# A change to a kernel

A Trainium2 kernel in raw Bass. Each change is traced through the code before it is run; then its result is given, and at the end why.

## The inputs

The reference program's inputs, by name, type and shape:

~~~text
L0_attn_x: float32 [8, 512, 256]
L0_attn_qkv_w: float32 [768, 256]
L0_attn_qkv_b: float32 [768]
L0_attn_w1w: float32 [64, 256]
L0_attn_w2w: float32 [64, 256]
L0_attn_r1w: float32 [64, 256]
L0_attn_r2w: float32 [64, 256]
L0_attn_memv_w: float32 [256, 256]
L0_attn_memv_b: float32 [256]
L0_attn_memg_w: float32 [16, 256]
L0_attn_memg_b: float32 [16]
L0_attn_mem_scale: float32 [16]
L0_attn_iter_mix: float32 []
L0_attn_out_w: float32 [256, 256]
L0_attn_out_b: float32 [256]
L0_attn_decay_logits: float32 [16]
L0_ffn_w1: float32 [4, 256, 1024]
L0_ffn_b1: float32 [4, 1024]
L0_ffn_w2: float32 [4, 1024, 256]
L0_ffn_b2: float32 [4, 256]
L0_ffn_wr: float32 [256, 4]
L0_ffn_br: float32 [4]
~~~

## The kernel

This version passes the check below. Parts that the changes do not touch are left out, as marked.

~~~python
from contextlib import ExitStack
import numpy as np
import concourse.bass as bass
from concourse import mybir
F32, F16, BF16, I32 = mybir.dt.float32, mybir.dt.float16, mybir.dt.bfloat16, mybir.dt.int32
ACT = mybir.ActivationFunctionType
ALU = mybir.AluOpType
AX = mybir.AxisListType
P = 128
B, T, D, H = 8, 512, 256, 16
DH = D // H
KC = D // P
C = T // P
NP2 = H // 2
NL = 6
W_SCALE = 64.0
# ... lines 17 to 20 left out
COL_END = 1296
LN_EPS = 1e-5
RSQRT_SEED = float(0x5F3759DF)
E, F = 4, 1024
N = B * T
HC = F // P
ROWS = 256
# ... lines 28 to 30 left out
ROW = D + 4
BLOCKS = N // P
GROUPS = [(0, 8), (8, 16), (16, 24), (24, 28), (28, BLOCKS)]
CHUNK = 1024
RAW_B = range(4, 10)
CHUNKS = 4
def stages_of_a_step():
    shorter = {
# ... lines 39 to 51 stand in the diff
        13: [],
    }
    maxima = {1: 3, 2: 5, 3: 6, 4: 2, 5: 3, 6: 6, 7: 5, 8: 5, 9: 3, 10: 2}
    order, piece, top = [], 0, 0
    for n in range(14):
        scores = [("scores", piece + q) for q in range((4, 4, 2)[n % 3] if n < 12 else 0)]
        piece += len(scores)
# ... lines 59 to 64 left out
        lists = [x for x in (scores, tops, shorter[n], values) if x]
# ... lines 66 to 69 left out
    for h in range(H):
        order.insert(order.index(("maxima", h + 22)) + 1, ("flip", h))
# ... lines 72 to 89 stand in the diff
        self.k, self.a, self.b = k, a, b
    def __add__(self, m):
# ... lines 92 to 101 left out
class Counter:
# ... lines 103 to 125 left out
    def stand(self, i):
        if isinstance(i, Count):
            self.eng.nop(nofuse=True)
def attention_and_ffn(nc, x_tok, x_tr, w_proj, qk_bias, v_bias, mem_bias, gate_bias, mem_scale, iter_mix, decay_logits, w_out,
                      out_bias, w_route, b_route, w_1, b_1, w_2, b_2, out):
    ctx = ExitStack()
    with ctx:
        sb = lambda name, shape, dt: ctx.enter_context(nc.sbuf_tensor(name, shape, dt))
        ps = lambda name: ctx.enter_context(nc.psum_tensor(name, [P, 512], F32))
        sem = lambda name: ctx.enter_context(nc.semaphore(name))
# ... lines 136 to 158 left out
        decay_t, at = carve(arena_a, at, (H, 2 * P), F32)
        mv_even, at = carve(arena_a, at, (C, D), F32)
        probs, after_probs = carve(arena_b, 0, (10, T), F32)
        w_stage, _ = carve(arena_b, 0, (KC, COL_END), F32)
        w_hi, at = carve(arena_b, after_probs, (KC, COL_END), F16)
        w_lo, at = carve(arena_b, at, (KC, COL_END), F16)
        x_f, at = carve(arena_b, at, (KC, T), F32)
# ... lines 166 to 169 left out
        qk_parts, at = carve(arena_b, at, (4, 2, T), F16)
        v_aug, at = carve(arena_b, at, (C, H, 32), F32)
        w_ffn, _ = carve(arena_a, 0, (E * CHUNKS * 2 * CHUNK,), F16)
        w_by_expert = w_ffn.rearrange("p (e w) -> p e w", e=E)
        w_raw, _ = carve(arena_a, 2 * 4 * CHUNK, (E * CHUNKS, CHUNK), F32)
# ... lines 175 to 178 left out
        at = 0
# ... lines 180 to 186 left out
        g_32, at = carve(arena_b, at, (4, ROWS), F32)
        base, at = carve(arena_b, at, (E, D), F32)
        c_all, at = carve(arena_b, at, (E, D), F32)
        assert at <= after_raw
        b2_all, at = carve(arena_b, after_raw, (E, D), F32)
        tau, at = carve(arena_b, at, (TABLE,), F32)
        over, at = carve(arena_b, at, (TABLE,), F32)
        in_expert, at = carve(arena_b, at, (TABLE,), F32)
        tokens_of, at = carve(arena_b, at, (TABLE,), F32)
        rows_to, at = carve(arena_b, at, (TABLE,), F32)
        past, at = carve(arena_b, at, (E - 1, TABLE,), F32)
        tab_f, at = carve(arena_b, at, (3, TABLE,), F32)
        tab_i, at = carve(arena_b, at, (2, TABLE,), I32)
        b1_now, at = carve(arena_b, at, (2, HC,), F32)
        gate_now, at = carve(arena_b, at, (2, 2,), F32)
        gate_part, at = carve(arena_b, at, (3, 2,), F32)
        token_now, at = carve(arena_b, at, (2, 2,), I32)
        c_sum, at = carve(arena_b, at, (D,), F32)
        bst_f, at = carve(arena_b, at, (BLOCKS, 6), F32)
        mean_var_f, at = carve(arena_b, at, (BLOCKS, 2), F32)
        rs_f, at = carve(arena_b, at, (4, BLOCKS), F32)
        shift_f, at = carve(arena_b, at, (BLOCKS,), F32)
        n_tok, at = carve(arena_b, at, (E,), I32)
        n_int, at = carve(arena_b, at, (E,), I32)
        starts, at = carve(arena_b, at, (E + 1,), F32)
        assert at <= 59552
        fin, at = carve(arena_a, 0, (BLOCKS, D), F32)
        ident = sb("ident", [P, P], F32)
        ident_b = sb("ident_b", [P, P], BF16)
        mask_st = sb("mask_st", [P, P], BF16)
        before = sb("before", [P, P], BF16)
# ... lines 218 to 220 left out
        mem_b = sb("mem_b", [P, D], F32)
# ... lines 222 to 224 left out
        out_b = sb("out_b", [P, D], F32)
# ... lines 226 to 239 left out
        res_of = [sb(f"res{n}", [P, C, ROW], F32) for n in range(2)]
# ... lines 241 to 267 left out
        mean_var = sb("mean_var", [P, C, 2], F32)
        rs = sb("rs", [P, 4, C], F32)
# ... lines 270 to 296 left out
        flip_ready, flip_done = map(sem, ("flip_ready", "flip_done"))
        small_in, w_in, w_rest_in, const_in, act_const, w_hi_done, dve_const, decay_set, decay_chain, tab_out, tab_in, rows_init = map(sem, (
            "small_in", "w_in", "w_rest_in", "const_in", "act_const", "w_hi_done", "dve_const", "decay_set", "decay_chain", "tab_out", "tab_in", "rows_init"))
        ident_set, masks_set, zeroed, route_set, fill_set, fill_out = map(sem, (
            "ident_set", "masks_set", "zeroed", "route_set", "fill_set", "fill_out"))
        x_in, xhi_done, xlo_done = map(sem, ("x_in", "xhi_done", "xlo_done"))
        qk_ready, qk_hi, qk_lo = map(sem, ("qk_ready", "qk_hi", "qk_lo"))
# ... lines 304 to 310 stand in the diff
            "pool_chain", "dve_chain_n", "dve_chain_m", "dve_chain_t", "dve_chain_o", "dve_chain_g", "dve_chain_s"))
        sq_done, ninv_done, outer_done, cs_ready, cs_read, memarg_done, memexp_done = map(sem, (
            "sq_done", "ninv_done", "outer_done", "cs_ready", "cs_read", "memarg_done", "memexp_done"))
        ot_ready, ot_read, z_done, zt_ready, zt_done, op_ready, y_done = map(sem, (
# ... lines 315 to 320 stand in the diff
            "rank_in", "rank_ready", "rank_read", "gate_arg", "gate_exp", "routed", "scattered", "lg_chain"))
        slot_done, key_const = map(sem, ("slot_done", "key_const"))
        raw_in = [sem(f"raw_in{m}") for m in range(2 * E)]
        whi_done, wlo_done, ffn_const, table_done = map(sem, ("whi_done", "wlo_done", "ffn_const", "table_done"))
        gb_done, gb_hi_done, gb_lo_done, c_ready, c_read, base_done = map(sem, (
            "gb_done", "gb_hi_done", "gb_lo_done", "c_ready", "c_read", "base_done"))
        rows_x_in = [sem(f"rows_x_in{n}") for n in range(2)]
        xt_ready, xt_hi_s, xt_lo_s, row_info, u_ready, gelu_done, ghi_done, hid_done = map(sem, (
            "xt_ready", "xt_hi_s", "xt_lo_s", "row_info", "u_ready", "gelu_done", "ghi_done", "hid_done"))
        y_ready, y_read, yg_done, added, b1_set, f_chain = map(sem, ("y_ready", "y_read", "yg_done", "added", "b1_set", "f_chain"))
        fin_in = [sem(f"fin_in{n}") for n in range(len(GROUPS))]
        fin_stats, fin_chain, fin_done, fin_done_pool, out_s = map(sem, ("fin_stats", "fin_chain", "fin_done", "fin_done_pool", "out_s"))
# ... lines 333 to 336 left out
        N_TABLES = 2 * (T - 1).bit_length()
        block = ctx.enter_context(nc.Block())
        stages = stages_of_a_step()
# ... lines 340 to 346 stand in the diff
            for stage, n in stages:
                if parts.get(stage, c) and stage in mine:
                    mine[stage](n)
        def schedule(eng, step):
            step(0, 0, True, False, False)
            step(1, 1, True, True, False)
            with eng.Fori(0, (B - 4) // 2) as k:
                step(Count(k, 2, 2), 0, True, True, True)
                step(Count(k, 2, 3), 1, True, True, True)
            step(B - 2, 0, True, True, True)
            step(B - 1, 1, True, True, True)
            step(B, 0, False, True, True)
            step(B + 1, 1, False, False, True)
# ... lines 360 to 373 left out
        def half(t):
            return t // 2 if isinstance(t, int) else Count(t.k, t.a // 2, t.b // 2)
# ... lines 376 to 378 left out
        def later(i, n):
            return (i if isinstance(i, int) else i.b) >= n
# ... lines 381 to 383 left out
        def _(sp):
# ... lines 385 to 454 left out
            def step(i, par, ab, c, t):
# ... lines 456 to 474 left out
                if t:
                    b = i - 2
                    sp.wait_ge(x1_done, n_of(4 * b + 4))
                    sp.dma_start(sums[bass.ds(value(b * T), T), :].rearrange("(c p) d -> p c d", p=P), res_of[par][:, :, 0:D]).then_inc(x1_out_s, 16)
                if ab and before_end(i, 1):
                    rows_to_dram(i + 1)
                    if not later(i, 1):
                        const_row_of_keys(1)
                    rows_from_dram(i + 1, 1 - par, 0)
                if isinstance(i, int) and i == B:
                    sp.wait_ge(cs_ready, 6 * B)
# ... lines 486 to 492 left out
                        rows_from_dram(i + 1, 1 - par, 1)
                if ab:
                    if t:
                        sp.wait_ge(x1_out_s, n_of(16 * (i - 1)))
                        sp.wait_ge(x1t_ready, n_of(4 * (i - 1)))
                        sp.wait_ge(scattered, n_of(128 * (i - 1)))
                        n_of.stand(i)
                    load_residual(i, par)
            sp.wait_ge(xlo_done, 1)
            load_x(1)
            rows_to_dram(0)
            sp.wait_ge(rows_init, 64)
            const_row_of_keys(0)
            for m in range(2):
                rows_from_dram(0, 0, m)
            schedule(sp, step)
            sp.wait_ge(scattered, 128 * B)
            sp.wait_ge(fill_out, 16 * (E + 1))
            sp.wait_ge(table_done, 2)
            def load_rows(t, par):
                first = sp.value_load(tab_i[0:1, 1, bass.ds(value(t), 1)], min_val=0, max_val=E * REGION - ROWS)
                sp.dma_start(rows_x[par], slots[bass.ds(first, ROWS), :].rearrange("(r p) d -> p r d", p=P)).then_inc(rows_x_in[par], 16)
# ... lines 515 to 535 left out
        def _(pool):
# ... lines 537 to 540 left out
            pool.affine_select(out=ident[:, :], in_=ident[:, :], compare_op=ALU.not_equal, fill=1.0, base=0,
                               pattern=[[-1, P]], channel_multiplier=1).then_inc(ident_set, 1)
# ... lines 543 to 553 left out
            pool.affine_select(out=mask_st[:, :], in_=mask_st[:, :], compare_op=ALU.is_ge, fill=NEG, base=0,
                               pattern=[[1, P]], channel_multiplier=-1).then_inc(masks_set, 1)
            pool.memset(k_st[1][:, :, :, :].bitcast(F32), 0.0).then_inc(zeroed, 1)
            def powers_of_decays():
                pool.wait_ge(decay_set, 2)
                n, done = 1, 0
# ... lines 560 to 570 left out
            def later_constants():
# ... lines 572 to 579 left out
                pool.iota(lane[:, :], [[P, C]], base=0, channel_multiplier=1, allow_small_or_imprecise_dtypes=True).then_inc(route_set, 1)
# ... lines 581 to 583 left out
                pool.affine_select(out=flip, in_=flip, compare_op=ALU.not_equal, fill=1.0, base=1 - P,
                                   pattern=[[1, P]], channel_multiplier=1).then_inc(route_set, 1)
                pool.memset(v_aug[:, :, :, DH:DH + 1], 1.0).then_inc(route_set, 1)
                pool.memset(fillers[:, :, D + 3:D + 4], -1.0).then_inc(fill_set, 1)
                pool.tensor_scalar(fillers[:, :, D:D + 1], lane[:, 0:2].unsqueeze(2), float(N), None, ALU.add).then_inc(fill_set, 1)
                pool.affine_select(out=before[:, :], in_=before[:, :], compare_op=ALU.is_ge, fill=0.0, base=-1,
                                   pattern=[[1, P]], channel_multiplier=-1).then_inc(route_set, 1)
                pool.tensor_copy(first_free[:, :], first_slot[:, :]).then_inc(route_set, 1)
                pool.tensor_copy(token[:, :], lane[:, :]).then_inc(route_set, 1)
            def step(i, par, ab, c, t):
# ... lines 594 to 600 left out
                def before_it(n):
                    pool.wait_ge(pool_chain, n_of(N_LINK * b + (2 + n)))
# ... lines 603 to 620 stand in the diff
                        if later(i, 2):
                            pool.wait_ge(memarg_done, n_of(b))
                    if n < 6:
# ... lines 624 to 626 left out
                        pool.tensor_tensor(dst[:, :, at:at + m], two[:, :, first + 1:4],
                                           one[:, :, first:first + 1].broadcast_to([P, nl, m]), ALU.mult).then_inc(pool_chain, 1)
                    elif n == 6:
                        before_it(6)
                        pool.tensor_tensor(ln, ta, tb, ALU.subtract).then_inc(pool_chain, 1)
                    elif n == 7:
# ... lines 633 to 637 left out
                def own(n):
# ... lines 639 to 644 left out
                    elif n < 5:
                        if n == 1:
                            before_it(9)
                            if later(i, 2):
                                pool.wait_ge(cs_ready, n_of(6 * b))
                        pool.tensor_tensor(outer[:, :, n - 1, :].rearrange("p h (a e) -> p h a e", a=NL),
                                           by_line(lines)[:, :, n - 1, :].unsqueeze(3).broadcast_to([P, H, NL, NL]),
                                           by_line(t2)[:, :, n - 1, :].unsqueeze(2).broadcast_to([P, H, NL, NL]), ALU.mult).then_inc(pool_chain, 1)
                    else:
                        dst, source, add = ((C, C - 1, 0), (C + 1, C, 1))[(n - 5) // 2]
                        before_it(8 + n)
                        if n % 2:
                            pool.tensor_tensor(outer[:, :, dst, :], outer[:, :, source, :],
                                               delta[:, :].unsqueeze(2).broadcast_to([P, H, NL * NL]), ALU.mult).then_inc(pool_chain, 1)
# ... lines 659 to 681 stand in the diff
            later_constants()
            schedule(pool, step)
            def tile(t, par, up, down):
                if down:
                    for m in range(2):
                        pool.wait_ge(yg_done, n_of(2 * (t - 1) + m + 1))
                        if m == 0 and later(t, 2):
                            pool.wait_ge(added, n_of(32 * (t - 1)))
                        n_of.stand(t)
                        pool.indirect_dma_start(sums, bass.IndirectOffsetOnAxis(ap=token_now[:, 1 - par, m:m + 1], axis=0),
                                                y_out[1 - par][:, m, :], None, compute_op=ALU.add).then_inc(added, 16)
            pool.wait_ge(x1_out_s, 16 * B)
# ... lines 694 to 696 left out
                for n in of_pool(range(first, end)):
                    pool.tensor_scalar(fin[:, n, :], fin[:, n, :], rs_f[:, 1, n:n + 1], shift_f[:, n:n + 1], ALU.mult, ALU.add).then_inc(fin_done_pool, 1)
# ... lines 699 to 704 stand in the diff
            def split_x(a, par):
                act.wait_ge(x_in, n_of(16 * a + 16))
# ... lines 707 to 709 left out
            act.activation(w_hi[:, :, 0:COL_VM], w_stage[:, :, 0:COL_VM], ACT.Copy, scale=W_SCALE).then_inc(w_hi_done, 1)
            def weights(n):
# ... lines 712 to 715 left out
                if n == 6:
                    act.wait_ge(st_ready, 40 * B)
                act.activation(w_ffn[:, 2 * CHUNK * n:2 * CHUNK * n + CHUNK], raw_chunks(n)[:, 0, :], ACT.Copy, scale=W_SCALE).then_inc(whi_done, 1)
            def queries(a, m):
# ... lines 720 to 723 left out
            def step(i, par, ab, c, t):
                def split_next(_):
                    if later(i, 1):
                        act.wait_ge(ln_ready, n_of(4 * i))
                    split_x(i + 1, 1 - par)
                def values_in(n):
                    b = i - 1
                    act.wait_ge(vm_ready, n_of(4 * b + n + 1))
                    if n == 0 and not later(i, 2):
                        act.wait_ge(route_set, 21)
                    if n == 0 and later(i, 2):
                        act.wait_ge(pv_done, n_of(12 * b))
                    act.activation(v_aug[:, n, :, 0:DH], ms_ps[0][:, 0:D].rearrange("p (h d) -> p h d", d=DH), ACT.Copy,
                                   scale=1.0 / W_SCALE).then_inc(v_done, 1)
                    act.activation(mv_of[1 - par][:, n, :], ms_ps[0][:, D:2 * D], ACT.Copy, scale=1.0 / W_SCALE).then_inc(mv_done, 1)
                res = res_of[par]
                def normalise(n):
# ... lines 741 to 746 stand in the diff
                def z_rows(n):
                    b = i - 2
                    act.wait_ge(zt_ready, n_of(4 * b + n + 1))
                    act.activation(z_t[:, n, :, :], ms_ps[n % 2][:, 0:D].rearrange("p (k t) -> p k t", k=KC), ACT.Copy).then_inc(zt_done, 1)
                def x1_rows(n):
# ... lines 752 to 754 left out
                def lines_out(n):
                    b = i - 1
                    if n == 0 and later(i, 2):
# ... lines 758 to 762 left out
                    act.activation(pts[:, :, :, place_of(n), :], bank[:, 0:256].rearrange("p (a h d) -> p a h d", a=4, d=4), ACT.Copy,
                                   scale=1.0 / W_SCALE).then_inc(ln_done, 1)
                def exps(piece):
                    b, g, q = i - 1, piece // 10, piece % 10
                    cls = min(q // 4, 2)
                    n = 3 * g + cls
                    act.wait_ge(st_ready, n_of(40 * b + piece + 1))
                    if q % 4 == 0 and (n >= 3 or later(i, 2)):
                        act.wait_ge(pv_done, n_of(12 * b + n - 2))
                    act.activation(probs[:, q, :], st_ps[piece % 2][:, :], ACT.Exp, scale=SCORE_SCALE).then_inc(exp_done, 1)
                def o_out(n):
# ... lines 774 to 776 left out
                    act.wait_ge(pv_done, n_of(12 * b + n + 1))
                    if g == 0 and later(i, 2):
                        act.wait_ge(ot_ready, n_of(4 * b))
                    act.activation(o_t[:, g, :], pv_ps[:, :], ACT.Copy).then_inc(o_evac, 1)
                def gate_exps(_):
                    act.wait_ge(gate_arg, n_of(i - 1))
                    act.activation(gk[:, 1, :], gk[:, 0, :], ACT.Exp).then_inc(gate_exp, 1)
                def maxima_rows(_):
                    for p in range(2):
                        act.wait_ge(mt_ready, n_of(2 * i + p + 1))
                        if p == 0 and later(i, 1):
                            act.wait_ge(mrow_in, n_of(32 * i))
                        act.activation(max_row[:, p, :], sm_ps[1 + p][0:32, 0:P], ACT.Copy, scale=-1.0 / M_SCALE).then_inc(mrow_done, 1)
# ... lines 790 to 796 stand in the diff
            act.wait_ge(w_rest_in, 16)
            act.activation(w_hi[:, :, COL_VM:], w_stage[:, :, COL_VM:], ACT.Copy, scale=W_SCALE).then_inc(w_hi_done, 1)
            act.wait_ge(dve_const, 3)
            for m in range(4):
# ... lines 801 to 806 stand in the diff
            act.activation(gelu_warm[:, :], gb[:, 0:1], ACT.Gelu)
            def rows_high(t, par):
                act.wait_ge(xt_ready, n_of(t + 1))
                if later(t, 2):
                    act.wait_ge(u_ready, n_of(HC * (t - 1)))
                act.activation(xt_hi[par], ms_ps[0][:, :].rearrange("p (k t) -> p k t", k=KC), ACT.Copy).then_inc(xt_hi_s, 1)
            def tile(t, par, up, down):
                if up:
                    act.wait_ge(b1_set, n_of(t + 1))
                    for hc in range(HC):
                        act.wait_ge(u_ready, n_of(HC * t + hc + 1))
                        if hc >= 4 or later(t, 1):
                            act.wait_ge(hid_done, n_of(HC * t + hc - 3))
                        act.activation(g_32[:, hc % 4, :], u_bank(hc)[:, 0:ROWS], ACT.Gelu, bias=b1_now[:, par, hc:hc + 1],
                                       scale=1.0 / W_SCALE).then_inc(gelu_done, 1)
# ... lines 822 to 825 left out
            for g, (first, end) in enumerate(GROUPS):
                act.wait_ge(fin_chain, 14 * (g + 1))
                for n in of_act(range(first, end)):
                    act.activation(fin[:, n, :], fin[:, n, :], ACT.Identity, bias=shift_f[:, n:n + 1], scale=rs_f[:, 1, n:n + 1]).then_inc(fin_done, 1)
        @block.tensor
        def _(pe):
# ... lines 832 to 834 left out
            def queries_and_keys(a, par, m, out):
                for kc in range(KC):
                    for n, (xs, ws) in enumerate(((x_hi, w_hi), (x_hi, w_lo), (x_lo, w_hi))):
                        last = pe.matmul(out[:, :], ws[:, kc, COL_QK + m * P:COL_QK + (m + 1) * P], xs[par][:, kc, 2:],
                                         start=kc == 0 and n == 0, stop=kc == KC - 1 and n == 2)
                last.then_inc(qk_ready, 1)
            def step(i, par, ab, c, t):
# ... lines 842 to 849 left out
                def project(out, b_par, cols, n_cols, shift, start):
                    for kc in range(KC):
                        for n, (xs, ws) in enumerate(((x_hi, w_hi), (x_hi, w_lo), (x_lo, w_hi))):
                            last = pe.matmul(out, xs[b_par][:, kc, shift:shift + P], ws[:, kc, cols:cols + n_cols],
# ... lines 854 to 859 left out
                def values_in(n):
# ... lines 861 to 863 left out
                def lines_in(n):
# ... lines 865 to 867 left out
                    last = project(out[:, 64:272], 1 - par, COL_LN, 208, 2 + n * P, False)
                    last.then_inc(ln_ready, 1)
                def scores(piece):
                    b, g, q = i - 1, piece // 10, piece % 10
                    ks, qs = k_st[1 - par], q_st[1 - par]
                    if piece == 0:
                        pe.wait_ge(mrow_in, n_of(32 * b + 32))
                        if not later(i, 2):
                            pe.wait_ge(flip_done, H)
                    if piece >= 2 or later(i, 2):
                        pe.wait_ge(exp_done, n_of(40 * b + piece - 1))
# ... lines 879 to 881 left out
                    elif q < 8:
                        blocks = [(4 * g + q - 4, 1, 0), (4 * g + q - 4, 3, 3 * P)]
                    else:
# ... lines 885 to 896 stand in the diff
                            pe.wait_ge(bias_done, 1)
                    if cls == 0 and (g >= 1 or later(i, 2)):
                        pe.wait_ge(o_evac, n_of(4 * b + g))
                    out = pv_ps
                    for s, at in (((0, 0),), ((1, 0), (3, 3 * P)), ((2, 0),))[cls]:
                        for hl in range(4):
                            slot, col = (hl, 0) if cls == 0 else (4 + hl, at) if cls == 1 else (8 + hl // 2, 2 * P * (hl % 2))
                            width = T - s * P
                            last = pe.matmul(out[32 * hl:32 * hl + 32, s * P:T], v_aug[:, s, 4 * g + hl, :], probs[:, slot, col:col + width],
                                             start=cls == 0, stop=cls == 2, skip_group_check=True)
                    last.then_inc(pv_done, 1)
                def maxima(piece):
                    ks, qs, j = k_st[par], q_st[par], piece // 5
# ... lines 910 to 923 left out
                    for m, (p, tile, at) in enumerate(maxima_blocks[piece % 5]):
                        width = (tile + 1) * P
# ... lines 926 to 929 left out
                    else:
                        both = out[:, 2 * P:4 * P].rearrange("p (m s) -> p m s", m=2) if piece % 5 < 4 else \
# ... lines 932 to 944 left out
                def memory(q):
# ... lines 946 to 950 left out
                    for hl, h in enumerate(range(3 * q, min(3 * q + 3, H))):
                        pe.matmul(out[:, hl * size:(hl + 1) * size], decay_t[:, h, 0:P], outer[:, h, 0:C, :].rearrange("p c e -> p (c e)"),
                                  start=hl == 0, stop=False, skip_group_check=True)
                        last = pe.matmul(out[:, hl * size:(hl + 1) * size - NL * NL], decay_t[:, h, P:2 * P],
                                         outer[:, h, C - 1:C + 2, :].rearrange("p c e -> p (c e)"), start=False, stop=True, skip_group_check=True)
                    last.then_inc(cs_ready, 1)
                def o_to_tokens(n):
# ... lines 958 to 961 left out
                    for g in range(4):
                        last = pe.transpose(out[:, g * P:(g + 1) * P], o_t[:, g, n * P:(n + 1) * P], ident[:, :])
                    last.then_inc(ot_ready, 1)
                def z_to_rows(n):
# ... lines 966 to 968 left out
                    for kc in range(KC):
                        last = pe.transpose(out[:, kc * P:(kc + 1) * P], zs[:, n, kc * P:(kc + 1) * P], ident[:, :])
                    last.then_inc(zt_ready, 1)
                def output_projection(n):
# ... lines 973 to 975 left out
                    for kc in range(KC):
                        last = pe.matmul(out[:, 0:D], z_t[:, n, kc, :], w_o[:, kc, :], start=kc == 0, stop=kc == KC - 1)
# ... lines 978 to 1037 left out
            def tile(t, par, up, down):
# ... lines 1039 to 1049 left out
                def second_layer(hc):
# ... lines 1051 to 1054 left out
                    for m in range(2):
                        for n, (gs, lo) in enumerate(((g_hi, 0), (g_hi, 1), (g_lo, 0))):
                            last = pe.matmul(y_ps[1 - par][:, m * D:(m + 1) * D], gs[1 - par][:, hc, m * P:(m + 1) * P],
# ... lines 1058 to 1083 left out
        def _(dve):
# ... lines 1085 to 1112 left out
            def deviation(mean_var, rs, k):
                var, y, h, u = (rs[:, n, :] for n in range(4))
                if k == 0:
                    return dve.tensor_scalar(var, mean_var[:, :, 1], LN_EPS, None, ALU.add)
                if k == 1:
                    return dve.tensor_scalar(h.bitcast(I32), var.bitcast(I32), 1, None, ALU.arith_shift_right)
                if k == 2:
                    return dve.tensor_scalar(y.bitcast(I32), h.bitcast(I32), -1.0, RSQRT_SEED, ALU.mult, ALU.add)
                if k == 3:
                    return dve.tensor_scalar(var, var, -0.5, None, ALU.mult)
                if k % 3 == 1:
                    return dve.tensor_tensor(u, y, y, ALU.mult)
                if k % 3 == 2:
                    return dve.tensor_tensor(h, u, var, ALU.mult)
                return dve.scalar_tensor_tensor(y, h, 1.5, y, ALU.add, ALU.mult)
            def weights(n):
# ... lines 1129 to 1132 left out
            def queries(a, m):
                dve.wait_ge(qk_hi, n_of(4 * a + m + 1))
                dve.scalar_tensor_tensor(qk_parts[:, m, 1, :], ms_ps[m % 2][:, :], qk_b[:, m:m + 1], qk_parts[:, m, 0, :],
# ... lines 1136 to 1142 stand in the diff
                    ins.then_inc(dve_chain_t, 1)
                def t_wait():
# ... lines 1145 to 1152 stand in the diff
                    b = i - 2
                    if part == 0:
                        for n in range(C):
                            dve.wait_ge(y_done, n_of(4 * b + n + 1))
                            t_chain(dve.bn_stats(bst[:, n, :], res[:, n, 0:D]))
                        for n in range(C):
                            dve.wait_ge(dve_chain_t, n_of(NT * b + n + 1))
# ... lines 1160 to 1169 stand in the diff
                NR = 19
                rl = [0]
                def r_chain(ins):
                    rl[0] += 1
                    ins.then_inc(lg_chain, 1)
                def r_wait():
                    dve.wait_ge(lg_chain, n_of(NR * (i - 2) + rl[0]))
                def choose(_):
                    b = i - 2
                    dve.wait_ge(lg_ready, n_of(b + 1))
                    dve.tensor_tensor(lg[:, :, :], ms_ps[0][:, 0:C * E].rearrange("p (n e) -> p n e", e=E),
                                      b_r[:, :].unsqueeze(1).broadcast_to([P, C, E]), ALU.add).then_inc(lg_done, 1)
                    dve.wait_ge(lg_done, n_of(b + 1))
                    for e in range(E - 1):
                        one = lg[:, :, e:e + 1].broadcast_to([P, C, E - 1 - e])
# ... lines 1185 to 1189 left out
                    dve.tensor_scalar(taken[:, :, :], place[:, :, :], 2.0, None, ALU.is_lt).then_inc(rank_in, 1)
# ... lines 1191 to 1203 left out
                def place_rows(_):
# ... lines 1205 to 1218 left out
                    dve.wait_ge(rank_read, n_of(2 * b + 2))
                    r_chain(dve.tensor_tensor(picked[:, :, :, :], chosen[:, :, :, :], slot_f[:, :, :].unsqueeze(1).broadcast_to([P, 2, C, E]), ALU.mult))
                    r_wait()
                    dve.tensor_reduce(slot_k[:, :, :], picked[:, :, :, :], AX.X, ALU.add).then_inc(slot_done, 1)
                    dve.wait_ge(slot_done, n_of(b + 1))
                    dve.tensor_copy(slot_i[:, par, :, :], slot_k[:, :, :]).then_inc(routed, 1)
                    assert rl[0] == NR, rl
                def maxima(piece):
                    dve.wait_ge(sm_ready, n_of(40 * i + piece + 1))
                    dve.tensor_reduce(maxes_of_blocks[:, piece // 5, piece % 5, :], sm_ps[piece % 3][:, :].rearrange("p (m s) -> p m s", s=P),
                                      AX.X, ALU.max).then_inc(sm_read, 1)
                def maxima_of_rows(_):
                    dve.wait_ge(sm_read, n_of(40 * i + 40))
                    if later(i, 1):
                        dve.wait_ge(mt_ready, n_of(2 * i))
                    by_tile = maxes[:, :].rearrange("p (a j n) -> p a j n", a=2, n=C)
                    by_piece = maxes_of_blocks[:, :, :, :].rearrange("p j q m -> p q j m")
                    halves = maxes_of_blocks[:, :, 4, :].rearrange("p j (a m) -> p a j m", a=2)
# ... lines 1237 to 1243 stand in the diff
                    dve.wait_ge(sq_done, n_of(b + 1))
                    if not later(i, 2):
                        dve.wait_ge(tab_in, 16 * N_TAB_IN)
                    dve.tensor_reduce(n2[:, :, :].rearrange("p a l -> p (a l)"), t1[:, :, :, :].rearrange("p a l d -> p (a l) d"), AX.X, ALU.add).then_inc(dve_chain_n, 1)
# ... lines 1248 to 1260 left out
                def memory(q):
# ... lines 1262 to 1272 left out
                def memory_scores(b):
# ... lines 1274 to 1293 left out
                    s_chain(dve.tensor_tensor(sg[:, 0, :].rearrange("p (h c) -> p h c", c=C), s12[:, 0, :].rearrange("p (h c) -> p h c", c=C),
                                              mem_s[:, :].unsqueeze(2).broadcast_to([P, H, C]), ALU.mult))
                    dve.wait_ge(ln_done, n_of(4 * b + 4))
                    s_chain(dve.tensor_tensor(sg[:, 1, :].rearrange("p (h c) -> p c h", c=C), gate_raw[:, :, :],
                                              gate_b[:, :].unsqueeze(1).broadcast_to([P, C, H]), ALU.add))
                    s_wait()
                    dve.tensor_scalar(sg[:, :, :], sg[:, :, :], -85.0, None, ALU.max).then_inc(memarg_done, 1)
                def o_out(n):
# ... lines 1302 to 1306 left out
                    dve.tensor_tensor(zs[:, n, :].rearrange("p (h d) -> p h d", d=DH), ot[:, :, 0:DH],
                                      rec[:, n, :].unsqueeze(2).broadcast_to([P, H, DH]), ALU.mult).then_inc(ot_read, 1)
                def z(n):
# ... lines 1310 to 1316 stand in the diff
                    b, links = i - 2, [0]
                    def g_link(ins):
# ... lines 1319 to 1325 left out
                    g_link(dve.tensor_reduce(gated[:, :], sg2[:, 0, :].rearrange("p (h c) -> p c h", c=C), AX.X, ALU.add))
                    g_link(dve.tensor_scalar(gated[:, :], gated[:, :], 1.0 / H, None, ALU.mult))
                    assert links[0] == NG
                run({"first_weights": weights, "weights": weights, "queries": lambda m: queries(i + 1, m), "projection": residual,
                     "layernorm": layernorm_1, "logits": choose, "rank": place_rows, "norms": norms, "maxima": maxima, "maxima_rows": maxima_of_rows, "memory": memory,
# ... lines 1331 to 1337 left out
            dve.tensor_tensor(out_b[:, :], out_b[:, :], pv_ps[:, 0:D], ALU.add).then_inc(bias_done, 1)
# ... lines 1339 to 1525 left out
~~~

## The check

Each version is built for the chip and then run in the instruction-level simulator with its race detector on. The run must end, and the outputs must be finite and agree with the reference within bounds. A version can fail by a data race, a semaphore race, a deadlock, NaN or inf, wrong values, a read of memory that it has not written, or a refusal by the build. The simulator fills memory that was never written with NaN and refuses most reads of bytes that still belong to an earlier tile.

## Change 1, to the kernel above

~~~diff
--- before.py
+++ after.py
@@ -39,13 +39,13 @@
         0: [("o_tokens", 0), ("o_tokens", 1), ("o_tokens", 2), ("memory_scores", 0), ("o_tokens", 3), ("values_in", 0)],
         1: [("memory_gates", 0), ("values_in", 1), ("lines_in", 0), ("values_in", 2), ("lines_in", 1), ("values_in", 3), ("z", 0), ("z", 1), ("lines_in", 2)],
         2: [("z", 2), ("lines_in", 3), ("z", 3), ("weights", 6), ("weights", 7), ("split", 0), ("z_rows", 0), ("z_rows", 1), ("z_rows", 2)],
-        3: [("z_rows", 3), ("weights", 8), ("projection", 0), ("projection", 1), ("weights", 9), ("projection", 2), ("projection", 3), ("nothing", 0), ("layernorm", 0), ("weights", 10)],
-        4: [("queries", 0), ("layernorm", 1), ("queries", 1), ("layernorm", 2), ("norms", 0), ("queries", 2), ("layernorm", 3)],
-        5: [("layernorm", 4), ("queries", 3), ("layernorm", 5), ("layernorm", 6), ("layernorm", 7), ("weights", 11), ("weights", 12), ("nothing", 1)],
-        6: [("first_weights", 0), ("normalise", 0), ("normalise", 1), ("normalise", 2), ("x1_rows", 0), ("x1_rows", 1), ("first_weights", 1), ("normalise", 3)],
-        7: [("x1_rows", 2), ("x1_rows", 3), ("first_weights", 2), ("weights", 13)],
-        8: [("logits", 0), ("memory", 0), ("memory", 1), ("first_weights", 3)],
-        9: [("gates", 0), ("rank", 0), ("weights", 14), ("weights", 15), ("nothing", 2), ("nothing", 3), ("memory", 2), ("memory", 3)],
+        3: [("z_rows", 3), ("weights", 8), ("projection", 0), ("projection", 1), ("weights", 9), ("projection", 2), ("projection", 3), ("nothing", 0), ("layernorm", 0), ("layernorm", 1), ("weights", 10)],
+        4: [("queries", 0), ("seed", 0), ("queries", 1), ("layernorm", 2), ("norms", 0), ("queries", 2), ("layernorm", 3)],
+        5: [("normalise", 0), ("queries", 3), ("normalise", 1), ("normalise", 2), ("x1_rows", 0), ("normalise", 3), ("x1_rows", 1), ("weights", 11), ("weights", 12), ("nothing", 1)],
+        6: [("first_weights", 0), ("x1_rows", 2), ("x1_rows", 3), ("first_weights", 1), ("logits", 0)],
+        7: [("first_weights", 2), ("gates", 0), ("weights", 13)],
+        8: [("rank", 0), ("memory", 0), ("memory", 1), ("first_weights", 3)],
+        9: [("weights", 14), ("weights", 15), ("nothing", 2), ("nothing", 3), ("memory", 2), ("memory", 3)],
         10: [("first_weights", 4), ("memory", 4), ("first_weights", 5), ("maxima_rows", 0)],
         11: [("memory", 5)],
         12: [("last_memory_scores", 0)],
@@ -72,18 +72,17 @@
     def after(stage, *more):
         at = order.index(stage) + 1
         order[at:at] = more
-    for n in range(12):
-        last = (4, 8, 10)[n % 3] + 10 * (n // 3) - 1
-        after(("scores", last), ("mask", n))
     after(("lines_in", 3), ("exterior", 0), ("exterior", 1))
     for n in range(2, 9):
         after(("scores", 8 + n), ("exterior", n))
-    after(("mask", 4), ("own", 0))
+    after(("scores", 17), ("own", 0))
     for n in range(1, 9):
         after(("scores", 18 + n), ("own", n))
-    after(("mask", 9), ("value_bias", 0))
-    after(("mask", 10), ("row_bias", 0))
-    after(("mask", 11), *(("scatter", n) for n in range(2 * C)))
+    for n in range(C):
+        after(("scores", 27 + n), ("value_bias", n))
+        after(("scores", 36 + n), ("row_bias", n))
+    for n in range(2 * C):
+        after(("scores", 32 + n), ("scatter", n))
     return order
 class Count:
     def __init__(self, k, a, b):
@@ -304,7 +303,7 @@
         rows_in = [sem(f"rows_in{m}") for m in range(2)]
         rows_out = [sem(f"rows_out{m}") for m in range(4)]
         sm_ready, mt_ready, sm_read, maxes_done, mrow_done, mrow_in = map(sem, ("sm_ready", "mt_ready", "sm_read", "maxes_done", "mrow_done", "mrow_in"))
-        st_ready, exp_done, masked, pv_done, o_evac = map(sem, ("st_ready", "exp_done", "masked", "pv_done", "o_evac"))
+        st_ready, exp_done, pv_done, o_evac = map(sem, ("st_ready", "exp_done", "pv_done", "o_evac"))
         vm_ready, v_done, mv_done, ln_ready, ln_done = map(sem, (
             "vm_ready", "v_done", "mv_done", "ln_ready", "ln_done"))
         pool_chain, dve_chain_n, dve_chain_m, dve_chain_t, dve_chain_o, dve_chain_g, dve_chain_s = map(sem, (
@@ -315,6 +314,7 @@
             "ot_ready", "ot_read", "z_done", "zt_ready", "zt_done", "op_ready", "y_done"))
         res_in = [sem(f"res_in{n}") for n in range(2)]
         bias_ready, bias_done, mvb_done, norm_ready = map(sem, ("bias_ready", "bias_done", "mvb_done", "norm_ready"))
+        var_done, seed_log, seed_done = map(sem, ("var_done", "seed_log", "seed_done"))
         res_done, x1_done, x1_out_s, x1t_ready, x1t_done, lg_ready, lg_done = map(sem, (
             "res_done", "x1_done", "x1_out_s", "x1t_ready", "x1t_done", "lg_ready", "lg_done"))
         rank_in, rank_ready, rank_read, gate_arg, gate_exp, routed, scattered, lg_chain = map(sem, (
@@ -340,7 +340,7 @@
         def run(mine, i, ab, c, t):
             at = i if isinstance(i, int) else None
             parts = {"maxima": ab, "maxima_rows": ab, "queries": ab and at != B - 1, "split": ab and at != B - 1, "flip": at == 0, "first_weights": at == B, "weights": at == B + 1, "nothing": at == B + 1}
-            for stage in ("o_tokens", "memory_gates", "z", "z_rows", "projection", "layernorm", "normalise", "x1_rows", "logits", "gates", "rank"):
+            for stage in ("o_tokens", "memory_gates", "z", "z_rows", "projection", "layernorm", "seed", "normalise", "x1_rows", "logits", "gates", "rank"):
                 parts[stage] = t
             parts["scatter"] = t
             parts["memory_scores"], parts["last_memory_scores"] = t and at != B + 1, at == B
@@ -603,18 +603,6 @@
                 def split_next(_):
                     if later(i, 1):
                         split_x(i + 1, 1 - par)
-                def mask(n):
-                    g, cls = n // 3, n % 3
-                    pool.wait_ge(exp_done, n_of(40 * b + 10 * g + (4, 8, 10)[cls]))
-                    n_of.stand(i)
-                    if cls < 2:
-                        diagonals = [probs[:, 4 * cls:4 * cls + 4, at:at + P] for at in ((0,), (0, 3 * P))[cls]]
-                    else:
-                        diagonals = [probs[:, 8:10, :].rearrange("p q (m t) -> p (q m) t", m=2)[:, :, 0:P]]
-                    for diagonal in diagonals:
-                        last = pool.affine_select(out=diagonal, in_=diagonal, compare_op=ALU.is_ge, fill=0.0, base=0,
-                                                  pattern=[[0, 4], [1, P]], channel_multiplier=-1)
-                    last.then_inc(masked, 1)
                 def exterior(n):
                     if n == 0:
                         pool.wait_ge(ln_done, n_of(4 * b + 4))
@@ -659,23 +647,25 @@
                         else:
                             pool.tensor_tensor(outer[:, :, dst, :], outer[:, :, dst, :], outer[:, :, add, :],
                                                ALU.add).then_inc(pool_chain if n == 6 else outer_done, 1)
-                def value_bias(_):
-                    pool.wait_ge(mv_done, n_of(4 * b + 4))
+                def value_bias(n):
+                    if n == 0:
+                        pool.wait_ge(mv_done, n_of(4 * b + 4))
                     mv = mv_of[1 - par]
-                    pool.tensor_tensor(mv[:, :, :], mv[:, :, :], mem_b[:, :].unsqueeze(1).broadcast_to([P, C, D]), ALU.add).then_inc(mvb_done, 1)
-                def row_bias(_):
-                    if not later(i, 2):
-                        pool.wait_ge(bias_done, 1)
-                    pool.wait_ge(res_in[1 - par], n_of(16 * half(b) + 16))
+                    pool.tensor_tensor(mv[:, n, :], mv[:, n, :], mem_b[:, :], ALU.add).then_inc(mvb_done, 1)
+                def row_bias(n):
+                    if n == 0:
+                        if not later(i, 2):
+                            pool.wait_ge(bias_done, 1)
+                        pool.wait_ge(res_in[1 - par], n_of(16 * half(b) + 16))
                     res = res_of[1 - par]
-                    pool.tensor_tensor(res[:, :, 0:D], res[:, :, 0:D], out_b[:, :].unsqueeze(1).broadcast_to([P, C, D]), ALU.add).then_inc(res_done, 1)
+                    pool.tensor_tensor(res[:, n, 0:D], res[:, n, 0:D], out_b[:, :], ALU.add).then_inc(res_done, 1)
                 def scatter(n):
                     if n == 0:
                         pool.wait_ge(routed, n_of(i - 1))
                         n_of.stand(i)
                     pool.indirect_dma_start(slots, bass.IndirectOffsetOnAxis(ap=slot_i[:, par, n // C, n % C:n % C + 1], axis=0),
                                             res_of[par][:, n % C, :], None).then_inc(scattered, 16)
-                run({"split": split_next, "mask": mask, "exterior": exterior, "own": own, "value_bias": value_bias, "row_bias": row_bias,
+                run({"split": split_next, "exterior": exterior, "own": own, "value_bias": value_bias, "row_bias": row_bias,
                      "scatter": scatter}, i, ab, c, t)
             powers_of_decays()
             split_x(1, 1)
@@ -699,6 +689,7 @@
         @block.scalar
         def _(act):
             n_of = Counter(act)
+            act.preload_act_table_set("natural_log_exp_and_others")
             act.wait_ge(small_in, 32)
             act.activation(h_tmp[:, 1:2], h_tmp[:, 0:1], ACT.Exp, scale=-1.0).then_inc(act_const, 1)
             act.activation(alpha[:, 1:2], alpha[:, 0:1], ACT.Exp, scale=-1.0).then_inc(act_const, 1)
@@ -741,6 +732,11 @@
                     if n == 0:
                         act.wait_ge(norm_ready, n_of(i - 1))
                     act.activation(res[:, n, 0:D], res[:, n, 0:D], ACT.Identity, bias=shift[:, n:n + 1], scale=rs[:, 1, n:n + 1]).then_inc(x1_done, 1)
+                def seed(_):
+                    act.wait_ge(var_done, n_of(i - 1))
+                    act.activation(rs[:, 2, :], rs[:, 0, :], ACT.Ln).then_inc(seed_log, 1)
+                    act.wait_ge(seed_log, n_of(i - 1))
+                    act.activation(rs[:, 1, :], rs[:, 2, :], ACT.Exp, scale=-0.5).then_inc(seed_done, 1)
                 def flip_out(h):
                     act.wait_ge(flip_ready, h + 1)
                     act.activation(decay_t[:, h, :], st_ps[h % 2][:, 0:2 * P], ACT.Copy).then_inc(flip_done, 1)
@@ -790,7 +786,7 @@
                 def memory_gates(_):
                     act.wait_ge(memarg_done, n_of(i - 1))
                     act.activation(sg2[:, :, :], sg[:, :, :], ACT.Exp, scale=-1.0).then_inc(memexp_done, 1)
-                run({"first_weights": weights, "weights": weights, "split": split_next, "values_in": values_in, "normalise": normalise,
+                run({"first_weights": weights, "weights": weights, "split": split_next, "values_in": values_in, "seed": seed, "normalise": normalise,
                      "queries": lambda m: queries(i + 1, m), "flip": flip_out, "z_rows": z_rows, "x1_rows": x1_rows, "lines_in": lines_out,
                      "scores": exps, "values": o_out, "gates": gate_exps, "maxima_rows": maxima_rows,
                      "memory_gates": memory_gates}, i, ab, c, t)
@@ -801,6 +797,7 @@
                 queries(0, m)
             act.wait_ge(const_in, 16 * N_CONST_IN)
             act.activation(gb[:, :], b1_all[:, :, :].rearrange("p e c -> p (e c)"), ACT.Gelu).then_inc(gb_done, 1)
+            act.preload_act_table_set("natural_log_exp_and_others")
             act.wait_ge(gb_done, 1)
             act.activation(gb_hi[:, :], gb[:, :], ACT.Copy).then_inc(gb_hi_done, 1)
             schedule(act, step)
@@ -885,12 +882,17 @@
                         blocks = [(4 * g + 2 * q - 16, 2, 0), (4 * g + 2 * q - 15, 2, 2 * P)]
                     for m, (h, s, at) in enumerate(blocks):
                         width = T - s * P
-                        last = pe.matmul(out[:, at:at + width], ks[:, h % 2, h // 2, s * P:(s + 1) * P], qs[:, h // 2, s * P:T],
-                                         start=m == 0, stop=True, skip_group_check=True)
-                    last.then_inc(st_ready, 1)
+                        pe.matmul(out[:, at:at + width], ks[:, h % 2, h // 2, s * P:(s + 1) * P], qs[:, h // 2, s * P:T],
+                                  start=m == 0, stop=False, skip_group_check=True)
+                    if q < 4:
+                        pe.matmul(out[:, 0:P], ident_b[:, :], mask_st[:, :], start=False, stop=True, skip_group_check=True).then_inc(st_ready, 1)
+                    else:
+                        both = out[:, :].rearrange("p (m t) -> p m t", t=P)[:, 0:4:3 if q < 8 else 2, :]
+                        pe.matmul(both, ident_b[:, :], mask_st[:, :].unsqueeze(1).broadcast_to([P, 2, P]),
+                                  start=False, stop=True, skip_group_check=True).then_inc(st_ready, 1)
                 def values(n):
                     b, g, cls = i - 1, n // 3, n % 3
-                    pe.wait_ge(masked, n_of(12 * b + n + 1))
+                    pe.wait_ge(exp_done, n_of(40 * b + 10 * g + (4, 8, 10)[cls]))
                     if n == 0:
                         pe.wait_ge(v_done, n_of(4 * b + 4))
                         if not later(i, 2):
@@ -1136,7 +1138,7 @@
                                          ALU.add, ALU.subtract).then_inc(qk_lo, 1)
             def step(i, par, ab, c, t):
                 res = res_of[par]
-                NT = 2 * C + 4 + 9
+                NT = 2 * C + 3
                 tl = [0]
                 def t_chain(ins):
                     tl[0] += 1
@@ -1145,8 +1147,7 @@
                     dve.wait_ge(dve_chain_t, n_of(NT * (i - 2) + tl[0]))
                 def residual(n):
                     b = i - 2
-                    if n == 0:
-                        dve.wait_ge(res_done, n_of(b + 1))
+                    dve.wait_ge(res_done, n_of(4 * b + n + 1))
                     dve.wait_ge(op_ready, n_of(4 * b + n + 1))
                     dve.tensor_tensor(res[:, n, 0:D], ms_ps[n % 2][:, 0:D], res[:, n, 0:D], ALU.add).then_inc(y_done, 1)
                 def layernorm_1(part):
@@ -1160,10 +1161,18 @@
                             n_of.stand(b)
                             t_chain(dve.bn_aggr(mean_var[:, n, :], bst[:, n, :]))
                         return
-                    for k in range(2 * part - 2, min(2 * part, 13)):
+                    var, y, h, u = (rs[:, n, :] for n in range(4))
+                    if part == 1:
                         t_wait()
-                        t_chain(deviation(mean_var, rs, k))
-                    if part == 7:
+                        dve.tensor_scalar(var, mean_var[:, :, 1], LN_EPS, None, ALU.add).then_inc(var_done, 1)
+                    elif part == 2:
+                        dve.wait_ge(seed_done, n_of(i - 1))
+                        t_chain(dve.tensor_tensor(u, y, y, ALU.mult))
+                        t_wait()
+                        t_chain(dve.scalar_tensor_tensor(h, u, -0.5, var, ALU.mult, ALU.mult))
+                    else:
+                        t_wait()
+                        t_chain(dve.scalar_tensor_tensor(y, h, 1.5, y, ALU.add, ALU.mult))
                         t_wait()
                         assert tl[0] == NT
                         dve.scalar_tensor_tensor(shift[:, :], mean_var[:, :, 0], -1.0, rs[:, 1, :], ALU.mult, ALU.mult).then_inc(norm_ready, 1)
@@ -1237,7 +1246,7 @@
                     dve.tensor_reduce(by_tile[:, :, :, 3], by_piece[:, 0:2, :, :], AX.X, ALU.max).then_inc(maxes_done, 1)
                     dve.tensor_reduce(by_tile[:, :, :, 2], by_piece[:, 2:4, :, 0:3], AX.X, ALU.max).then_inc(maxes_done, 1)
                     dve.tensor_reduce(by_tile[:, :, :, 1], halves, AX.X, ALU.max).then_inc(maxes_done, 1)
-                    dve.tensor_copy(by_tile[:, :, :, 0], by_piece[:, 2:4, :, 3]).then_inc(maxes_done, 1)
+                    dve.tensor_reduce(by_tile[:, :, :, 0], by_piece[:, 2:4, :, 3:4], AX.X, ALU.max).then_inc(maxes_done, 1)
                 def norms(_):
                     b = i - 1
                     NN = 3
@@ -1310,7 +1319,7 @@
                     b = i - 2
                     if n == 0:
                         dve.wait_ge(dve_chain_g, n_of(NG * (b + 1)))
-                        dve.wait_ge(mvb_done, n_of(b + 1))
+                        dve.wait_ge(mvb_done, n_of(4 * b + 4))
                     dve.wait_ge(ot_read, n_of(4 * b + n + 1))
                     dve.scalar_tensor_tensor(zs[:, n, :], mv_of[par][:, n, :], gated[:, place_of(n):place_of(n) + 1], zs[:, n, :], ALU.mult, ALU.add).then_inc(z_done, 1)
                 def gates(_):
~~~

### Trace

1. The hunks, in order.
- Stage lists: `seed` is new. `normalise` moves to stage 5, `logits` to 6, `gates` to 7 and `rank` to 8, ahead of `memory` 0 and 1.
- Order insertions: `mask` goes. `value_bias` and `row_bias` split in four. `scatter` n follows score 32+n.
- Semaphores: `masked` goes; `var_done`, `seed_log`, `seed_done` come. `run` gates `seed` by `t`.
- Pool: `mask` is removed; the two biases work per n.
- ACT: two table preloads, and `seed` on `rs` rows 0, 1, 2.
- PE: `scores` adds a mask matmul into `st_ps`; `values` waits on `exp_done`.
- DVE: NT, `residual`, `layernorm_1`, one maxima reduction, and the `z` wait.

2. Mask content. `mask_st` is kept where t − s ≥ 0, else NEG (`pattern=[[1, P]], channel_multiplier=-1`). The removed select had the same pattern with s on partitions. `ident_b` as stationary gives ident.T @ mask = mask. For q<4 the diagonal block is at columns 0:128. For q 4..7 the blocks sit at 0 (s=1, width 384) and 384 (s=3, width 128); `0:4:3` picks 0 and 3. For q 8, 9 they sit at 0 and 256; `0:4:2` picks 0 and 2. Output and moving operand are both [128, 2, 128], 256 columns in one bank. The geometry matches.

3. Does the extra matmul accumulate? The first block has `start=m == 0` and clears the bank's bits. The second finds clear bits and overwrites. Both set bits on their columns, and the mask matmul with start=False adds, as the Trainium skill's PSUM rules on `has_written` state. Columns 128:512 at q<4 never see a stop. The skill says last_mm has no effect, and `values` already leaves columns 0:128 without a stop before `o_evac` reads them, under the same `skip_group_check`.

4. Is NEG large enough after SCORE_SCALE? Both constants are in lines left out. The mask is bf16, which admits large magnitudes. Nothing printed shows it too small.

5. Order of mask operands. PE needs `masks_set` and `ident_b`. `mask_st` is written by Pool at the start. The PE lines that wait on it are left out. Step 0 runs `maxima` before any `scores` (b = i−1 starts at step 1), and the maxima build a `both` output view of the same form. Their hidden lines probably use the mask.

6. `st_ready` is incremented once per piece, now by the last matmul. 40 per step still matches `n_of(40 * b + piece + 1)`. Matmuls complete in program order, so all blocks have landed.

7. `values` n waits for `exp_done` 40b + 10g + (4, 8, 10). For n=0: 4; n=5: 20; n=11: 40. ACT writes those slots before that count. The slot reuse wait `pv_done` 12b+n−2 on ACT is untouched. Pool no longer touches `probs`, so the removed pair of waits guards nothing there. Did the ones column of `v_aug` rely on it? ACT waits `route_set` 21 before its first `v_done`, and PE waits `v_done`. That closes it.

8. Did other Pool work lean on the mask's `exp_done` wait? `exterior` 0 waits `ln_done` and `memarg_done`; `own` 1 waits `cs_ready` 6b; `value_bias` 0 waits `mv_done` 4b+4; `row_bias` 0 waits `res_in`; `scatter` 0 waits `routed`. `own` 0 is in hidden lines. Pool `split_next` shows no wait of its own before `split_x`, whose body is hidden, but the change leaves it alone.

9. Bias counts. `res_done` rises four per step; `residual` n waits 4b+n+1: 1 for b=0, n=0, and 32 for b=7, n=3. `row_bias` n touches `res[:, n, 0:D]`, the slice that residual n uses. `mvb_done` 4b+4 covers all of `z`. `out_b` waits `bias_done` in the first trip and program order covers the rest.

10. LayerNorm counts. Part 0: 4 + 4 = 8 links. Part 2: two. Part 3: one. Total 11 = 2·4+3, so the assert holds. Step 3 runs parts 0 and 1; step 4 runs seed, part 2, part 3. No part 4 to 7 remains listed.

11. Seed dataflow. DVE writes var and raises `var_done`; ACT waits i−1 (1 at i=2), takes Ln into row 2, waits `seed_log`, writes Exp(−0.5·ln) into row 1. DVE waits `seed_done`, then u = y², h = −0.5·u·var, y = (h+1.5)·y. This is one Newton step on a good seed, so the relative error becomes about 1.5e². The chain waits stand between each pair.

12. Overwrites across steps. ACT rewrites `rs` row 2 after DVE's part 3 read it; `norm_ready` of the former step was waited for by `normalise` 0 on ACT. DVE rewrites var after the former `seed_done`. Row 1's readers are `normalise` on ACT itself, ordered by ACT's wait on `x1t_ready` in `x1_rows`, which PE raises after its wait on `x1_done`, and the DVE ops of parts 2 and 3, the shift op last, ordered by `norm_ready`. No gap remains.

13. Tables. The Trainium skill lists both exp and ln in `natural_log_exp_and_others`, with cheap functions in every set. Gelu runs between the two preloads. Whether the builder offers `preload_act_table_set` is not printed.

14. The maxima reduction: input `by_piece[:, 2:4, :, 3:4]` is [128, 2, 8, 1], output [128, 2, 8]. A max over one element is a copy; `maxes_done` still gets four.

15. Deadlock through order. Each engine follows one list. `seed` follows `layernorm` 1, `normalise` 0 follows part 3, `x1_rows` 0 and 1 follow `normalise` 2 and 3, `rank` (stage 8) precedes score 32 (stage 9), and thus scatter 0. Eight scatters give 128 per step, as SP expects. The logits, gates, rank order for `lg_chain` is kept.

16. `rank` before `memory` 0 and 1. Logits use `ms_ps[0]`. The banks and waits of PE's rank and memory are left out. If rank shared a bank with memory and waited on `cs_read` of memory 1, PE would block itself; if rank stays in the logits' bank apart from memory, nothing changes. The printed lines do not decide it.

17. Register waits. The DMA keeps `n_of.stand(i)`. The new waits precede activation, matmul, tensor_tensor and scalar_tensor_tensor, forms already used after such waits.

18. No fault follows from printed lines. The riskiest new access is the mask matmul onto score columns, closed by `start=m == 0` with the later start=False, and by `exp_done` in `values`. The remaining risk is the rank and memory swap in hidden bank waits, which would show as a hang or PSUM race. The forecast is a pass.

Verdict before the run: it passes the check (chance of passing: 70 in 100).

### Result

The version failed with a semaphore race.

~~~text
SemaphoreRace: Pool (I-972) increments semaphore 190:scattered from 128 to 144 and is not ordered after SP (I-339)'s wait for it >= 128, which can be met by Pool (I-887) (incremented it to 16), Pool (I-890) (incremented it to 32), Pool (I-893) (incremented it to 48), Pool (I-896) (incremented it to 64), Pool (I-899) (incremented it to 80), Pool (I-906) (incremented it to 96), Pool (I-910) (incremented it to 112), Pool (I-914) (incremented it to 128) and also by Pool (I-890) (incremented it to 32), Pool (I-893) (incremented it to 48), Pool (I-896) (incremented it to 64), Pool (I-899) (incremented it to 80), Pool (I-906) (incremented it to 96), Pool (I-910) (incremented it to 112), Pool (I-914) (incremented it to 128) and this update: on hardware the wait may pass after either.
~~~

## Trying a fix

Pool's update taking `scattered` from 128 to 144 is `scatter` 0 of step 3; SP's wait for 128 closes step 2, just before `load_residual(2, 0)`. Formerly `row_bias` followed `mask` 10 and `scatter` followed `mask` 11, so Pool waited for `res_in[0]`, raised by that load, before any scatter of step 3. The change puts `row_bias` 0 after score 36 but `scatter` 0 after score 32. The scatter's own wait, `routed` 2, reaches back only to the previous residual. It is thus ordered neither after SP's wait nor after the eight DMA increments counted. The repair must put the `res_in` wait before `scatter` 0. Moving `row_bias` n to score 28+n restores that for every step with a later SP wait; a new wait in `scatter` would need an exception at B+1, where no residual is loaded.

~~~diff
--- before.py
+++ after.py
@@ -81,5 +81,5 @@
     for n in range(C):
         after(("scores", 27 + n), ("value_bias", n))
-        after(("scores", 36 + n), ("row_bias", n))
+        after(("scores", 28 + n), ("row_bias", n))
     for n in range(2 * C):
         after(("scores", 32 + n), ("scatter", n))
~~~

All four biases now end at score 31, so Pool meets `res_in` before score 32's scatter, and SP issued that load after its `scattered` wait. No count changes. The load belongs to the former step, so the earlier wait closes no visible cycle; `bias_done` is also needed by PE's first `values`. The main risk is a second order lost with `mask`, or a hidden bank wait disturbed by the earlier `rank`, which this race hid. Chance of passing: 82 in 100.

The patched version passed the check.

The pass confirms that `res_in` ahead of `scatter` 0 orders the scatters; a chip was not tried. The body of `load_residual`, which the try takes to raise `res_in`, is among the lines left out; the pass agrees with that reading. The try's "must" is too strong: any wait that orders `scatter` 0 after SP's wait, or after the eight increments it counted, would also do. This cures the fault and adds no wait: the split biases and the spread scatters stay. It gives up the later place of `row_bias`, so Pool meets the `res_in` wait at score 28, with the rest of its list behind it. Placing the scatters behind `row_bias` 0 at score 36 is another place to mend.

## Why change 1 failed

The deciding rule is that an increment which a wait did not count is safe when ordered after that wait, or after the increments it counted. The Trainium skill's DMA page gives the reason: DMAs in flight on one semaphore can fill each other's count. Before the change, the `res_in` wait in `row_bias` stood ahead of all eight scatters. The result on a chip could be wrong: the load may overwrite `res_of[0]` while a scatter of step 2 still reads it. That corruption was not run.

The trace in hindsight. Step 8 missed the fault, though the waits it names are right. It listed "`row_bias` 0 waits `res_in`; `scatter` 0 waits `routed`" as separate facts and assumed that each block needed only its own wait. It never asked which wait had stood before the scatters on Pool. Step 15 then matched totals: "Eight scatters give 128 per step, as SP expects". A right total does not show that the next step's increments come after the wait.

Step 1 had the evidence: scatter n after score 32+n, with `row_bias` split. Scatter 4 is inserted last at score 36, so setting 32..36 against 36 puts five scatters ahead of the `res_in` wait. Step 7's statement that the removed waits guard nothing is made about `probs` and stands. Step 16's worry about `rank` and `memory` was left undecided; the patched version keeps that order and passes. Step 18 was false where it said "No fault follows from printed lines": the order insertions, the `row_bias` and `scatter` waits and SP's wait are all printed. It named the `rank` and `memory` swap as the remaining risk instead.

To carry over. When DMA issues move earlier on a queue, list every wait that they now precede, including those of unrelated blocks. For a completion semaphore shared across steps, check that the next step's first increment is still ordered after the previous step's wait or after the increments it counted.
